# Moving the transpose of y out of the tw ring into the product banks, with new ring sizes and a new schedule for copy, transpose, scale and store

A Trainium2 kernel in raw Bass, reviewed for correctness before it was run.

## The reference

~~~python
import numpy as np
import jax
import jax.numpy as jnp
def _softmax(x, axis=-1):
    return jax.nn.softmax(x, axis=axis)
def _gelu(x):
    return jax.nn.gelu(x, approximate=True)
def _silu(x):
    return jax.nn.silu(x)
def _sigmoid(x):
    return jax.nn.sigmoid(x)
def _layernorm(x, axis=-1, eps=1e-05):
    m = jnp.mean(x, axis=axis, keepdims=True)
    v = jnp.var(x, axis=axis, keepdims=True)
    return (x - m) / jnp.sqrt(v + eps)
def _scatter_add(tgt, idx, src, axis=0):
    return tgt.at[idx].add(src)
def _segment_sum(src, seg, n):
    return jax.ops.segment_sum(src, seg, n)
kernel_name = 'mk_adj_resnorm_d1_adj_r2_8ff179'
def setup_inputs(seed: int=0):
    np.random.seed(seed)
    _w = jnp.asarray
    def _rec_inputs():
        import jax
        import jax.numpy as jnp
        _gk = jax.random.key(seed)
        x = -0.000929 + 1 * jax.random.normal(jax.random.fold_in(_gk, 1), (8, 2048, 64), jnp.float32)
        _w = (1.0 + jnp.arange(2048, dtype=jnp.float32)) ** (-0.5)
        _w = _w / _w.mean()
        _pij = jnp.clip(0.00390625 * _w[:, None] * _w[None, :], 0.0, 1.0)
        _a = jax.random.uniform(jax.random.fold_in(_gk, 2), (8, 2048, 2048)) < _pij
        _a = jnp.logical_or(_a, jnp.eye(2048, dtype=bool))
        _af = _a.astype(jnp.float32)
        _af = _af * jax.random.uniform(jax.random.fold_in(_gk, 3), (8, 2048, 2048), jnp.float32, 0.05, 1)
        adj = _af
        return (x, adj)
    x, adj = _rec_inputs()
    def _L0_gnn_setup():
        import jax, jax.numpy as jnp
        import numpy as np
        B, N, C, R = (4, 2048, 64, 16)
        EPS = 1e-12
        key = jax.random.key(seed)
        k_x, k_w, k_u = jax.random.split(key, 3)
        x = jax.random.normal(k_x, (B, N, C), dtype=jnp.float32)
        W = jax.random.uniform(k_w, (B, N, N), dtype=jnp.float32)
        U = 0.01 * jax.random.normal(k_u, (N, R), dtype=jnp.float32)
        w_scale = jnp.asarray(1.0, dtype=jnp.float32)
        return {'x': x, 'W': W, 'U': U, 'w_scale': w_scale}
    _L0_gnn_all = _L0_gnn_setup()
    _L0_gnn_in = {k: v for k, v in _L0_gnn_all.items() if k in ('U', 'w_scale')}
    del _L0_gnn_all
    return {'x': x, 'adj': adj, 'L0_gnn_U': _L0_gnn_in['U'], 'L0_gnn_w_scale': _L0_gnn_in['w_scale']}
def reference(x, adj, L0_gnn_U, L0_gnn_w_scale):
    import jax
    import jax.numpy as jnp
    def _L0_gnn_ref(x, W, U, w_scale):
        import jax, jax.numpy as jnp
        import numpy as np
        B, N, C, R = (4, 2048, 64, 16)
        EPS = 1e-12
        Ws = 0.5 * (W + jnp.swapaxes(W, -1, -2))
        A = jax.nn.sigmoid(U @ U.T)
        K = Ws * A[None, :, :]
        deg = jnp.maximum(K.sum(axis=-1), EPS)
        d = jax.lax.rsqrt(deg)
        K = K * d[:, :, None] * d[:, None, :]
        return w_scale * jnp.einsum('bnm,bmc->bnc', K, x)
    x = _layernorm(x + _L0_gnn_ref(x, adj, L0_gnn_U, L0_gnn_w_scale), axis=-1)
    return x
_drawn_inputs = setup_inputs
def setup_inputs(seed=0):
    import zlib
    import numpy as np
    out = dict(_drawn_inputs(seed))
    spreads = {}
    factors = {'L0_gnn_U': 64.0}
    for name, (base, spread) in spreads.items():
        noise = np.random.default_rng([zlib.crc32(name.encode()), seed]).standard_normal(out[name].shape)
        drawn = base * np.exp(spread * noise) if base else spread * noise
        out[name] = jnp.asarray(drawn.astype(out[name].dtype))
    for name, factor in factors.items():
        out[name] = (out[name] * factor).astype(out[name].dtype)
    return out
~~~

## The kernel before

This version passed the check below.

~~~python
from contextlib import ExitStack
import numpy as np
import concourse.bass as bass
from concourse import mybir
ALU = mybir.AluOpType
ACT = mybir.ActivationFunctionType
F32 = mybir.dt.float32
F32R = mybir.dt.float32r
AX_X = mybir.AxisListType.X
P = 128
G = 4
UW = G * P
DEG_EPS = 1e-12
LN_EPS = 1e-5
STEPS = [(0, 0), (1, 0), (1, 1), (2, 0), (3, 0), (2, 1), (3, 1), (3, 2), (2, 2), (3, 3)]
FIRST_LOADS = [u for i, j in STEPS for u in (((j, i), (i, j)) if i != j else ((i, j),))]
Z_GROUPS = [(0, G, 4), (G, 2 * G, 6), (2 * G, 3 * G, 8), (3 * G, 4 * G, 9)]
NZ = len(Z_GROUPS)
PAIRS = [((0, 0), (0, 1)), ((0, 2), (0, 3)), ((1, 0), (1, 1)), ((1, 2), (1, 3)),
         ((2, 0), (2, 1)), ((3, 0), (3, 1)), ((2, 2), (2, 3)), ((3, 2), (3, 3))]
PAIR_OF = {u: q for q, pair in enumerate(PAIRS) for u in pair}
Z_OF_PAIR = {0: 0, 2: 1, 4: 2, 5: 3}
LAST_PAIR_OF_Z = [1, 3, 6, 7]
LAST_PAIR_OF_BANK = [5, 7]
LOADS = [(0, 1), (0, 0)] + [u for pair in PAIRS[1:] for u in pair]
def lower_width(step, r):
    i, j = STEPS[step]
    return UW if i != j else P * (r + 1)
def upper_rows(step):
    return G if STEPS[step][0] != STEPS[step][1] else G - 1
LOWER = [(s, r) for s in range(len(STEPS)) for r in range(G)]
UPPER = [(s, r) for s in range(len(STEPS)) for r in range(upper_rows(s))]
NL, NU, NQ = len(LOWER), len(UPPER), len(PAIRS)
RING = 3
UPPERS_TO = [sum(upper_rows(t) for t in range(s + 1)) for s in range(len(STEPS))]
A_AT = [sum(lower_width(*g) for g in LOWER[:n]) for n in range(NL + 1)]
UPPER_LAG = 2
PRODUCT_ROWS = [29, 29, 31, 31, 37, 37, 37, 37, 41, 41, 41, 41, 45, 45, 45, 45, 45, 45, 48, 48, 48, 48, 48, 48, 53, 53, 57, 57, 62, 62, 62, 64]
DEG_ROWS = [25, 34, 40, 43]
Z_ROWS = [26, 37, 43, 45]
KEEP_ROW = 61
SCALE_ROW = 51
COPY_ROWS = [65, 65]
Y_ROW = 70
Y_SCALE_ROWS = [70, 71]
ADD_ROWS = [71, 72, 73, 74]
MEAN_ROW = 76
CENTER_ROWS = [76, 77, 78, 79]
SQUARE_ROW = 80
VAR_ROW = 82
DIVIDE_ROWS = [86, 87, 88, 89]
STORE_PAIR = 4
LN_PARTS = 4
X_AFTER = 9
GATES = 3
OWN = sum(row < NL for row in PRODUCT_ROWS[G - 1::G])
Y_SLOT = Y_ROW % NL
def upper_row_of(s, r):
    return (s + 1) * G + r + UPPER_LAG
def gates_before(row):
    return min(NL, 1 + GATES * row // 2) if row else 0
def due(row, lag, clock):
    return clock == NL * lag + row
LAST_PAIRS = [n for n in PAIRS[OWN:] if n[0][1] == 0] + [n for n in PAIRS[OWN:] if n[0][1] != 0]
LAST_BANK0 = sum(n[0][1] == 0 for n in PAIRS[OWN:])
LAST_Y_CHUNK = 2
def kernel_body(nc, x, adj, u, w_scale, out):
    B, N, C = x.shape
    R = u.shape[1]
    NC = N // P
    NU_SIDE = N // UW
    assert N == NU_SIDE * UW and 2 * C == P and 4 * R <= P and NU_SIDE == 4
    with ExitStack() as ctx:
        def sb(name, shape, dt=F32, scope=ctx):
            return scope.enter_context(nc.sbuf_tensor(name, shape, dt))
        def sem(name):
            return ctx.enter_context(nc.semaphore(name))
        with ExitStack() as early:
            ut_a = sb("ut_a", [P, N], F32R, early)
            ut_b = sb("ut_b", [P, N], F32R, early)
            stack_a = sb("stack_a", [P, NC, P], F32, early)
            stack_b = sb("stack_b", [P, NC, P], F32, early)
        place = [(2, 2), (3, 3), (3, 2), (2, 3)]
        place += [n for n in FIRST_LOADS if n not in place]
        K = {n: sb(f"k_{n[0]}{n[1]}", [P, G, UW]) for n in place}
        A = sb("gate", [P, A_AT[NL]])
        xt = sb("xt", [P, NC, C])
        x_keep = sb("x_keep", [P, NC, C])
        z = sb("z", [P, NC, C])
        h = sb("h", [P, NC, C])
        y_sb = sb("y_sb", [P, 2, UW])
        ident = sb("ident", [P, P])
        deg_parts = sb("deg_parts", [P, NC, 5])
        deg = sb("deg", [P, NC])
        d = sb("d", [P, NC])
        f = sb("f", [P, NC])
        minus_half = sb("minus_half", [P, NC])
        mean = sb("mean", [P, NC])
        var = sb("var", [P, NC])
        rstd = sb("rstd", [P, NC])
        ws = sb("ws", [P, 1])
        u_sb = h[:, :, :].rearrange("p n c -> p (n c)")[:, 0:NC * R].rearrange("p (n r) -> p n r", n=NC)
        tw = ctx.enter_context(nc.psum_tensor("tw", [P, RING, UW], F32))
        kt = ctx.enter_context(nc.psum_tensor("kt", [P, RING, UW], F32))
        yp = ctx.enter_context(nc.psum_tensor("yp", [P, 2, UW], F32))
        y_bank = [(Y_SLOT + k) % RING for k in range(2)]
        def tw_bank(g):
            return (g if g < Y_SLOT else g + 2) % RING
        def h_last(k):
            return K[(1, 0)][:, k, :].rearrange("p (n c) -> p n c", c=C)
        loaded = {n: sem(f"loaded_{n[0]}{n[1]}") for n in LOADS}
        h_moved, ws_loaded, x_loaded = sem("h_moved"), sem("ws_loaded"), sem("x_loaded")
        x_kept = sem("x_kept")
        const_ready, ident_ready = sem("const_ready"), sem("ident_ready")
        high_ready, stack_ready = sem("high_ready"), sem("stack_ready")
        ut_done, ut_copied = sem("ut_done"), sem("ut_copied")
        uu_done, gate_ready = sem("uu_done"), sem("gate_ready")
        tw_done, sum_done, lower_done = sem("tw_done"), sem("sum_done"), sem("lower_done")
        kt_done, upper_done = sem("kt_done"), sem("upper_done")
        deg_summed, deg_ready, d_ready, z_ready = sem("deg_summed"), sem("deg_ready"), sem("d_ready"), sem("z_ready")
        prod_done, y_copied, yt_done = sem("prod_done"), sem("y_copied"), sem("yt_done")
        f_ready, y_scaled, h_ready = sem("f_ready"), sem("y_scaled"), sem("h_ready")
        h_summed, mean_ready, centered, squared = sem("h_summed"), sem("mean_ready"), sem("centered"), sem("squared")
        sq_summed, var_ready, rstd_ready, normed = sem("sq_summed"), sem("var_ready"), sem("rstd_ready"), sem("normed")
        UT_BANKS = [(yp, 0), (yp, 1), (tw, 0), (tw, 1), (tw, 2), (kt, 0), (kt, 1), (kt, 2)]
        first_unit = {m: min(q for q, pair in enumerate(PAIRS) for n in pair if n[1] == m) for m in range(NU_SIDE)}
        last_unit = {m: max(q for q, pair in enumerate(PAIRS) for n in pair if n[1] == m) for m in range(NU_SIDE)}
        def rows_of(t, b):
            return t[b, :, :].rearrange("(n p) c -> p n c", p=P)
        def per_row(v, n0, n1):
            return v[:, n0:n1].unsqueeze(2).broadcast_to([P, n1 - n0, C])
        block = ctx.enter_context(nc.Block())
        @block.sync
        def _(sp):
            def load_unit(b, n):
                i, j = n
                src = adj[b, i * UW:(i + 1) * UW, j * UW:(j + 1) * UW].rearrange("(g p) m -> p g m", p=P)
                sp.dma_start(K[n][:, :, :], src).then_inc(loaded[n], 16)
            sp.dma_start(u_sb, u.rearrange("(n p) r -> p n r", p=P)).then_inc(h_moved, 16)
            for k, n in enumerate(FIRST_LOADS):
                if k == X_AFTER:
                    sp.dma_start(xt[:, :, :], rows_of(x, 0)).then_inc(x_loaded, 16)
                if n in ((3, 2), (2, 3)):
                    sp.wait_ge(ut_done, 8)
                if n in ((2, 2), (3, 3)):
                    sp.wait_ge(uu_done, NL)
                load_unit(0, n)
            def load_pair(b, q):
                sp.wait_ge(prod_done, b * NQ + (q + 1 - NQ))
                for n in (LOADS[0:2] if q == 0 else PAIRS[q]):
                    load_unit(b, n)
            def store(b):
                sp.wait_ge(normed, LN_PARTS * (b + 1))
                sp.dma_start(rows_of(out, b), h[:, :, :]).then_inc(h_moved, 16)
            for q in range(NQ):
                load_pair(1, q)
            with sp.Fori(2, B) as b:
                for q in range(NQ):
                    load_pair(b, q)
                    if q == STORE_PAIR:
                        store(b - 2)
            store(B - 2)
            for k in range(2):
                sp.wait_ge(normed, LN_PARTS * (B - 1) + (k + 1))
                sp.dma_start(rows_of(out, B - 1)[:, 8 * k:8 * k + 8, :], h_last(k)).then_inc(h_moved, 16)
            sp.wait_ge(h_moved, 16 * (B + 2))
        @block.gpsimd
        def _(pool):
            nc.gpsimd.memset(ident[:, :], 0.0).then_inc(const_ready, 1)
            pool.wait_ge(const_ready, 1)
            nc.gpsimd.affine_select(out=ident[:, :], in_=ident[:, :], compare_op=ALU.not_equal, fill=1.0,
                                    base=0, pattern=[[-1, P]], channel_multiplier=1).then_inc(ident_ready, 1)
            nc.gpsimd.memset(minus_half[:, :], -0.5).then_inc(const_ready, 1)
            pool.wait_ge(const_ready, 2)
            def part(k):
                return slice(k * NC // LN_PARTS, (k + 1) * NC // LN_PARTS)
            def add_x(b, k):
                if k == 0:
                    pool.wait_ge(x_kept, b + 1)
                pool.wait_ge(y_scaled, 2 * b + (2 * k // LN_PARTS + 1))
                nc.gpsimd.tensor_tensor(h[:, part(k), :], h[:, part(k), :], x_keep[:, part(k), :],
                                        ALU.add).then_inc(h_ready, 1)
            def center(b, k):
                if k == 0:
                    pool.wait_ge(mean_ready, b + 1)
                nc.gpsimd.tensor_tensor(h[:, part(k), :], h[:, part(k), :],
                                        per_row(mean, part(k).start, part(k).stop),
                                        ALU.add).then_inc(centered, 1)
            def spread(b):
                pool.wait_ge(var_ready, b + 1)
                nc.gpsimd.tensor_tensor(rstd[:, :], var[:, :], minus_half[:, :], ALU.pow).then_inc(rstd_ready, 1)
            def divide(b, k):
                if k == 0:
                    pool.wait_ge(rstd_ready, b + 1)
                nc.gpsimd.tensor_tensor(h[:, part(k), :], h[:, part(k), :],
                                        per_row(rstd, part(k).start, part(k).stop),
                                        ALU.mult).then_inc(normed, 1)
            def degrees(b, k):
                pool.wait_ge(deg_ready, NZ * b + (k + 1))
                s = slice(*Z_GROUPS[k][:2])
                nc.gpsimd.tensor_tensor(d[:, s], deg[:, s], minus_half[:, s], ALU.pow).then_inc(d_ready, 1)
            def beside_row(b, row):
                pool.wait_ge(lower_done, b * NL + row)
            def beside(b, row, lag):
                for k in range(NZ):
                    if due(row, lag, DEG_ROWS[k]):
                        degrees(b, k)
                for k in range(LN_PARTS):
                    if due(row, lag, ADD_ROWS[k]):
                        beside_row(b + lag, row)
                        add_x(b, k)
                    if due(row, lag, CENTER_ROWS[k]):
                        beside_row(b + lag, row)
                        center(b, k)
                    if due(row, lag, DIVIDE_ROWS[k]):
                        beside_row(b + lag, row)
                        divide(b, k)
                if due(row, lag, VAR_ROW):
                    spread(b)
            def steps(b, lags):
                for row in range(NL):
                    for lag in range(lags - 1, -1, -1):
                        beside(b - lag, row, lag)
            steps(0, 1)
            steps(1, 2)
            with pool.Fori(2, B) as b:
                steps(b, 3)
            for k in range(NZ):
                if DEG_ROWS[k] >= NL:
                    degrees(B - 1, k)
            for k in range(LN_PARTS):
                if ADD_ROWS[k] >= 2 * NL:
                    add_x(B - 2, k)
            for k in range(LN_PARTS):
                if CENTER_ROWS[k] >= 2 * NL:
                    center(B - 2, k)
            if VAR_ROW >= 2 * NL:
                spread(B - 2)
            for k in range(LN_PARTS):
                if DIVIDE_ROWS[k] >= 2 * NL:
                    divide(B - 2, k)
            pool.wait_ge(normed, LN_PARTS * (B - 1))
            for k in range(2):
                pool.wait_ge(var_ready, B - 1 + (k + 1))
                s = slice(8 * k, 8 * k + 8)
                nc.gpsimd.tensor_tensor(rstd[:, s], var[:, s], minus_half[:, s], ALU.pow).then_inc(rstd_ready, 1)
        @block.tensor
        def _(pe):
            def bank_free(b, place, first, b_of_y):
                before = place - RING
                if before in (Y_SLOT, Y_SLOT + 1):
                    if b_of_y is not None:
                        pe.wait_ge(y_scaled, 2 * b_of_y + (before - Y_SLOT + 1))
                elif before >= 0 or not first:
                    pe.wait_ge(sum_done, b * NL + (before + 1 if before < Y_SLOT else before - 1))
            def transpose_adjacency(b, s, r, first, b_of_y):
                i, j = STEPS[s]
                g = s * G + r
                if r == 0:
                    pe.wait_ge(loaded[(j, i)], b * 16 + 16)
                bank_free(b, g if g < Y_SLOT else g + 2, first, b_of_y)
                for c in range(lower_width(s, r) // P):
                    t = pe.transpose(tw[:, tw_bank(g), c * P:(c + 1) * P], K[(j, i)][:, c, r * P:(r + 1) * P],
                                     ident[:, :])
                t.then_inc(tw_done, 1)
            def transpose_rows(b, s, r, first):
                i, j = STEPS[s]
                g = UPPER.index((s, r))
                if r == 0:
                    pe.wait_ge(lower_done, b * NL + G * (s + 1))
                if not first or g >= RING:
                    pe.wait_ge(upper_done, b * NU + (g + 1 - RING))
                chunks = range(G) if i != j else range(r + 1, G)
                for k, c in enumerate(chunks):
                    t = pe.transpose(kt[:, g % RING, k * P:(k + 1) * P], K[(i, j)][:, c, r * P:(r + 1) * P],
                                     ident[:, :])
                t.then_inc(kt_done, 1)
            def product(b, q, c, first):
                if c == 0:
                    if q in Z_OF_PAIR:
                        pe.wait_ge(z_ready, NZ * b + (Z_OF_PAIR[q] + 1))
                    if q == 0 and first:
                        pe.wait_ge(gate_ready, NL)
                    elif q < 2 and not first:
                        pe.wait_ge(y_copied, 2 * b + (q - 1))
                for n, m in PAIRS[q]:
                    at = (m % 2) * C
                    t = pe.matmul(yp[at:at + C, m // 2, :], z[:, n * G + c, :], K[(n, m)][:, c, :],
                                  start=(q == first_unit[m] and c == 0), stop=(q == last_unit[m] and c == G - 1))
                if c == G - 1:
                    t.then_inc(prod_done, 1)
            def transpose_last_y(k):
                pe.wait_ge(y_copied, 2 * B - 2 + (k + 1))
                if k == 0:
                    pe.wait_ge(y_scaled, 2 * B - 2)
                for c in range(G):
                    t = pe.transpose(tw[:, y_bank[k], c * P:(c + 1) * P], K[(0, 0)][:, k, c * P:(c + 1) * P],
                                     ident[:, :])
                t.then_inc(yt_done, 1)
            def transpose_y(b, ending=False):
                for k in range(2):
                    pe.wait_ge(y_copied, 2 * b + (k + 1))
                    if not ending:
                        bank_free(b + Y_ROW // NL, Y_SLOT + k, False, None)
                    elif k == 0:
                        pe.wait_ge(sum_done, B * NL)
                    for c in range(G):
                        t = pe.transpose(tw[:, y_bank[k], c * P:(c + 1) * P], y_sb[:, k, c * P:(c + 1) * P], ident[:, :])
                    t.then_inc(yt_done, 1)
            def outer_product(g):
                s, r = LOWER[g]
                i, j = STEPS[s]
                if g >= 2:
                    pe.wait_ge(gate_ready, g - 1)
                w = lower_width(s, r)
                pe.matmul(yp[:, g % 2, 0:w], ut_a[:, (i * G + r) * P:(i * G + r + 1) * P],
                          ut_b[:, j * UW:j * UW + w], start=True, stop=True).then_inc(uu_done, 1)
            def products_at(b, row, lag, first):
                for at in range(NQ * G):
                    if due(row, lag, PRODUCT_ROWS[at]):
                        product(b, at // G, at % G, first)
            def uppers_at(b, row, lag, first):
                for up in UPPER:
                    if due(row, lag, upper_row_of(*up)):
                        transpose_rows(b, *up, first)
            def steps(b, lags):
                b_of_y = b - Y_ROW // NL if lags > Y_ROW // NL else None
                for row in range(NL):
                    if row == Y_SLOT and b_of_y is not None:
                        transpose_y(b_of_y)
                    transpose_adjacency(b, *LOWER[row], lags == 1, b_of_y)
                    if lags == 1:
                        for g in range(gates_before(row), gates_before(row + 1)):
                            outer_product(g)
                    for lag in range(lags - 1, -1, -1):
                        products_at(b - lag, row, lag, lags - lag == 1)
                    for lag in range(lags - 1, -1, -1):
                        uppers_at(b - lag, row, lag, lags - lag == 1)
            pe.wait_ge(ident_ready, 1)
            for k, (dst, bank) in enumerate(UT_BANKS):
                if k < 2:
                    pe.wait_ge(stack_ready, k + 1)
                src = (stack_a, stack_b)[k % 2]
                for n in range(G):
                    t = pe.transpose(dst[:, bank, n * P:(n + 1) * P], src[:, G * (k // 2) + n, :], ident[:, :])
                t.then_inc(ut_done, 1)
            pe.wait_ge(ut_copied, 8)
            steps(0, 1)
            steps(1, 2)
            with pe.Fori(2, B) as b:
                steps(b, 3)
            for row in range(NL):
                uppers_at(B - 1, row, 1, False)
            if Y_ROW >= 2 * NL:
                transpose_y(B - 2, ending=True)
            for q, pair in enumerate(LAST_PAIRS):
                if pair in PAIRS and PAIRS.index(pair) in Z_OF_PAIR:
                    pe.wait_ge(z_ready, NZ * (B - 1) + (Z_OF_PAIR[PAIRS.index(pair)] + 1))
                for c in range(G):
                    if q == LAST_BANK0 and c == LAST_Y_CHUNK:
                        transpose_last_y(0)
                    for n, m in pair:
                        at = (m % 2) * C
                        t = pe.matmul(yp[at:at + C, m // 2, :], z[:, n * G + c, :], K[(n, m)][:, c, :],
                                      start=False, stop=(q in (LAST_BANK0 - 1, NQ - OWN - 1) and c == G - 1))
                t.then_inc(prod_done, 1)
            transpose_last_y(1)
        @block.scalar
        def _(act):
            def gate_row(g):
                w = lower_width(*LOWER[g])
                act.wait_ge(uu_done, g + 1)
                nc.scalar.activation(A[:, A_AT[g]:A_AT[g] + w], yp[:, g % 2, 0:w],
                                     ACT.Sigmoid).then_inc(gate_ready, 1)
            def upper_row(b, s, r):
                i, j = STEPS[s]
                g = UPPER.index((s, r))
                c0, part = (0, i) if i != j else (P * (r + 1), 4)
                n = j * G + r
                act.wait_ge(kt_done, b * NU + (g + 1))
                nc.scalar.activation(K[(j, i)][:, r, c0:UW], kt[:, g % RING, 0:UW - c0], ACT.Copy,
                                     accum_out=deg_parts[:, n, part:part + 1]).then_inc(upper_done, 1)
            def copy_y(b, k, first):
                act.wait_ge(prod_done, b * NQ + (LAST_PAIR_OF_BANK[k] + 1))
                if not first:
                    act.wait_ge(sq_summed, b)
                nc.scalar.activation(y_sb[:, k, :], yp[:, k, :], ACT.Copy).then_inc(y_copied, 1)
            def square(b):
                act.wait_ge(centered, LN_PARTS * (b + 1))
                nc.scalar.activation(y_sb[:, :, :].rearrange("p k w -> p (k w)"),
                                     h[:, :, :].rearrange("p n c -> p (n c)"), ACT.Square).then_inc(squared, 1)
            def keep_x(b, first):
                act.wait_ge(x_loaded, b * 16 + 16)
                if not first:
                    act.wait_ge(h_ready, LN_PARTS * b)
                nc.scalar.activation(x_keep[:, :, :].rearrange("p n c -> p (n c)"),
                                     xt[:, :, :].rearrange("p n c -> p (n c)"), ACT.Copy).then_inc(x_kept, 1)
            def load_x(b):
                act.dma_start(xt[:, :, :], rows_of(x, b)).then_inc(x_loaded, 16)
            def uppers_at(b, row, lag):
                for up in UPPER:
                    if due(row, lag, upper_row_of(*up)):
                        upper_row(b, *up)
            def beside(b, row, lag, first):
                if due(row, lag, KEEP_ROW):
                    keep_x(b, first)
                    act.wait_ge(z_ready, NZ * (b + 1))
                    act.wait_ge(x_kept, b + 1)
                    load_x(b + 1)
                for k in range(2):
                    if due(row, lag, COPY_ROWS[k]):
                        copy_y(b, k, first)
                if due(row, lag, SQUARE_ROW):
                    square(b)
            def steps(b, lags):
                for row in range(NL):
                    if lags == 1:
                        for g in range(gates_before(row), gates_before(row + 1)):
                            gate_row(g)
                    for lag in range(lags - 1, -1, -1):
                        uppers_at(b - lag, row, lag)
                    for lag in range(lags - 1, -1, -1):
                        beside(b - lag, row, lag, lags - lag == 1)
            act.dma_start(ws[:, :], w_scale.partition_broadcast(P)).then_inc(ws_loaded, 16)
            for k in range(4):
                act.wait_ge(ut_done, 2 * k + 2)
                src, bank = UT_BANKS[2 * k + 1]
                nc.scalar.activation(ut_b[:, k * UW:(k + 1) * UW], src[:, bank, :], ACT.Copy).then_inc(ut_copied, 1)
            steps(0, 1)
            steps(1, 2)
            with act.Fori(2, B) as b:
                steps(b, 3)
            for row in range(NL):
                uppers_at(B - 1, row, 1)
            if SQUARE_ROW >= 2 * NL:
                square(B - 2)
            for k in range(2):
                act.wait_ge(prod_done, B * NQ - (len(LAST_PAIRS) - LAST_BANK0 if k == 0 else 0))
                nc.scalar.activation(K[(0, 0)][:, k, :], yp[:, k, :], ACT.Copy).then_inc(y_copied, 1)
                act.wait_ge(centered, LN_PARTS * (B - 1) + (k + 1))
                nc.scalar.activation(K[(0, 1)][:, k, :], K[(1, 0)][:, k, :], ACT.Square).then_inc(squared, 1)
        @block.vector
        def _(dve):
            def add_row(b, g):
                s, r = LOWER[g]
                w = lower_width(s, r)
                row = K[STEPS[s]][:, r, 0:w]
                if r == 0:
                    dve.wait_ge(loaded[STEPS[s]], b * 16 + 16)
                dve.wait_ge(tw_done, b * NL + (g + 1))
                nc.vector.tensor_tensor(row, tw[:, tw_bank(g), 0:w], row, ALU.add).then_inc(sum_done, 1)
            def gate_product(b, g, first):
                s, r = LOWER[g]
                i, j = STEPS[s]
                w = lower_width(s, r)
                row = K[(i, j)][:, r, 0:w]
                if first:
                    dve.wait_ge(gate_ready, g + 1)
                dve.wait_ge(sum_done, b * NL + (g + 1))
                nc.vector.tensor_tensor_reduce(row, row, A[:, A_AT[g]:A_AT[g] + w], 1.0, 0.0, ALU.mult, ALU.add,
                                               deg_parts[:, i * G + r, j:j + 1]).then_inc(lower_done, 1)
            def sum_degrees(b, k):
                n0, n1, top = Z_GROUPS[k]
                dve.wait_ge(lower_done, b * NL + G * (top + 1))
                dve.wait_ge(upper_done, b * NU + UPPERS_TO[top])
                nc.vector.tensor_reduce(deg[:, n0:n1], deg_parts[:, n0:n1, :], AX_X, ALU.add).then_inc(deg_summed, 1)
                dve.wait_ge(deg_summed, NZ * b + (k + 1))
                nc.vector.tensor_scalar(deg[:, n0:n1], deg[:, n0:n1], 0.5, DEG_EPS, ALU.mult,
                                        ALU.max).then_inc(deg_ready, 1)
            def make_z(b, k, first):
                n0, n1, _ = Z_GROUPS[k]
                dve.wait_ge(d_ready, NZ * b + (k + 1))
                dve.wait_ge(x_loaded, b * 16 + 16)
                if not first:
                    dve.wait_ge(prod_done, b * NQ + (LAST_PAIR_OF_Z[k] + 1 - NQ))
                nc.vector.tensor_tensor(z[:, n0:n1, :], xt[:, n0:n1, :], per_row(d, n0, n1),
                                        ALU.mult).then_inc(z_ready, 1)
            def scale(b):
                dve.wait_ge(d_ready, NZ * b + NZ)
                nc.vector.tensor_scalar(f[:, :], d[:, :], ws[:, 0:1], 0.5, ALU.mult, ALU.mult).then_inc(f_ready, 1)
            def scale_y(b, k):
                if k == 0:
                    dve.wait_ge(f_ready, b + 1)
                    dve.wait_ge(h_moved, b * 16 + 16)
                dve.wait_ge(yt_done, 2 * b + (k + 1))
                src = tw[:, y_bank[k], :].rearrange("p (c half e) -> p half c e", c=G, half=2)
                fk = f[:, 8 * k:8 * k + 8].rearrange("p (half c) -> p half c", half=2).unsqueeze(3)
                dst = h[:, 8 * k:8 * k + 8, :].rearrange("p (half c) e -> p half c e", half=2)
                nc.vector.tensor_tensor(dst, src, fk.broadcast_to([P, 2, G, C]),
                                        ALU.mult).then_inc(y_scaled, 1)
            def row_mean(b):
                dve.wait_ge(h_ready, LN_PARTS * (b + 1))
                nc.vector.tensor_reduce(mean[:, :], h[:, :, :], AX_X, ALU.add).then_inc(h_summed, 1)
                dve.wait_ge(h_summed, b + 1)
                nc.vector.tensor_scalar(mean[:, :], mean[:, :], -1.0 / C, None, ALU.mult).then_inc(mean_ready, 1)
            def row_var(b):
                dve.wait_ge(squared, b + 1)
                nc.vector.tensor_reduce(var[:, :], y_sb[:, :, :].rearrange("p k (n c) -> p (k n) c", c=C), AX_X,
                                        ALU.add).then_inc(sq_summed, 1)
                dve.wait_ge(sq_summed, b + 1)
                nc.vector.tensor_scalar(var[:, :], var[:, :], 1.0 / C, LN_EPS, ALU.mult,
                                        ALU.add).then_inc(var_ready, 1)
            def beside(b, row, lag, first):
                for k in range(2):
                    if due(row, lag, Y_SCALE_ROWS[k]):
                        scale_y(b, k)
                if due(row, lag, MEAN_ROW):
                    row_mean(b)
                if due(row, lag, VAR_ROW):
                    row_var(b)
                for k in range(NZ):
                    if due(row, lag, DEG_ROWS[k]):
                        sum_degrees(b, k)
                    if due(row, lag, Z_ROWS[k]):
                        make_z(b, k, first)
                if due(row, lag, SCALE_ROW):
                    scale(b)
            def steps(b, lags):
                for g in range(NL):
                    add_row(b, g)
                    if g:
                        gate_product(b, g - 1, lags == 1)
                    elif lags > 1:
                        gate_product(b - 1, NL - 1, lags == 2)
                    for lag in range(lags - 1, -1, -1):
                        beside(b - lag, g, lag, lags - lag == 1)
            def finish_last(k):
                s, hk, done = slice(8 * k, 8 * k + 8), h_last(k), B - 1 + (k + 1)
                parts_done = LN_PARTS * (B - 1) + (k + 1)
                dve.wait_ge(yt_done, 2 * B - 2 + (k + 1))
                src = tw[:, y_bank[k], :].rearrange("p (c half e) -> p half c e", c=G, half=2)
                fk = f[:, s].rearrange("p (half c) -> p half c", half=2).unsqueeze(3)
                nc.vector.tensor_tensor(hk.rearrange("p (half c) e -> p half c e", half=2), src,
                                        fk.broadcast_to([P, 2, G, C]), ALU.mult).then_inc(y_scaled, 1)
                dve.wait_ge(y_scaled, 2 * B - 2 + (k + 1))
                nc.vector.tensor_tensor(hk, hk, xt[:, s, :], ALU.add).then_inc(h_ready, 1)
                dve.wait_ge(h_ready, parts_done)
                if k == 0:
                    dve.wait_ge(centered, LN_PARTS * (B - 1))
                nc.vector.tensor_reduce(mean[:, s], hk, AX_X, ALU.add).then_inc(h_summed, 1)
                dve.wait_ge(h_summed, done)
                nc.vector.tensor_scalar(mean[:, s], mean[:, s], -1.0 / C, None, ALU.mult).then_inc(mean_ready, 1)
                dve.wait_ge(mean_ready, done)
                nc.vector.tensor_tensor(hk, hk, per_row(mean, 8 * k, 8 * k + 8), ALU.add).then_inc(centered, 1)
                dve.wait_ge(squared, done)
                if k == 0:
                    dve.wait_ge(rstd_ready, B - 1)
                nc.vector.tensor_reduce(var[:, s], K[(0, 1)][:, k, :].rearrange("p (n c) -> p n c", c=C), AX_X,
                                        ALU.add).then_inc(sq_summed, 1)
                dve.wait_ge(sq_summed, done)
                nc.vector.tensor_scalar(var[:, s], var[:, s], 1.0 / C, LN_EPS, ALU.mult,
                                        ALU.add).then_inc(var_ready, 1)
                dve.wait_ge(rstd_ready, done)
                nc.vector.tensor_tensor(hk, hk, per_row(rstd, 8 * k, 8 * k + 8), ALU.mult).then_inc(normed, 1)
            nc.vector.memset(deg_parts[:, :, :], 0.0)
            nc.vector.memset(stack_a[:, :, 4 * R:P], 0.0)
            nc.vector.memset(stack_b[:, :, 4 * R:P], 0.0)
            dve.wait_ge(h_moved, 16)
            for part, t in ((0, stack_a), (2, stack_a), (0, stack_b), (1, stack_b)):
                last = nc.vector.tensor_copy(t[:, :, part * R:(part + 1) * R].bitcast(F32R), u_sb)
            last.then_inc(high_ready, 1)
            dve.wait_ge(high_ready, 1)
            high = stack_a[:, :, 0:R]
            for t, parts in ((stack_a, (1, 3)), (stack_b, (2, 3))):
                for part in parts:
                    last = nc.vector.tensor_tensor(t[:, :, part * R:(part + 1) * R], u_sb, high, ALU.subtract)
                last.then_inc(stack_ready, 1)
            for k in range(4):
                dve.wait_ge(ut_done, 2 * k + 1)
                src, bank = UT_BANKS[2 * k]
                nc.vector.tensor_copy(ut_a[:, k * UW:(k + 1) * UW], src[:, bank, :]).then_inc(ut_copied, 1)
            dve.wait_ge(ws_loaded, 16)
            steps(0, 1)
            steps(1, 2)
            with dve.Fori(2, B) as b:
                steps(b, 3)
            gate_product(B - 1, NL - 1, False)
            for k in range(NZ):
                if DEG_ROWS[k] >= NL:
                    sum_degrees(B - 1, k)
                if Z_ROWS[k] >= NL:
                    make_z(B - 1, k, False)
            for k in range(2):
                if Y_SCALE_ROWS[k] >= 2 * NL:
                    scale_y(B - 2, k)
            if MEAN_ROW >= 2 * NL:
                row_mean(B - 2)
            if VAR_ROW >= 2 * NL:
                row_var(B - 2)
            scale(B - 1)
            dve.wait_ge(f_ready, B)
            for k in range(2):
                finish_last(k)
_INS = ["x", "adj", "L0_gnn_U", "L0_gnn_w_scale"]
def kernel(**inputs):
    import concourse.bacc as bacc
    from concourse.bass_utils import run_bass_kernel_spmd
    nc = bacc.Bacc("TRN2", target_bir_lowering=False, num_devices=1, dynamic_dma_scratch_size=4096)
    arrays, args = {}, []
    for name in _INS:
        a = np.ascontiguousarray(inputs[name])
        if a.ndim == 0:
            a = a.reshape(1)
        arrays[f"in_{name}_dram"] = a
        args.append(nc.dram_tensor(f"in_{name}_dram", a.shape, mybir.dt.from_np(a.dtype), kind="ExternalInput").ap())
    shape = inputs["x"].shape
    args.append(nc.dram_tensor("out_dram", shape, mybir.dt.from_np(np.dtype("float32")), kind="ExternalOutput").ap())
    kernel_body(nc, *args)
    result = run_bass_kernel_spmd(nc, [arrays], core_ids=[0])
    return result.results[0]["out_dram"]
~~~

## The change

The transposed product y no longer borrows two slots of the adjacency ring. Each half is copied to `y_sb`, transposed back into the `yp` bank it came from, scaled from there, and the bank is then released to the next batch's products. This leaves `tw` as a plain ring of four banks, with `kt` at two. The copy, transpose and scale of the first half move earlier, and the store of an earlier batch moves behind the load of pair 6.

~~~diff
--- before.py
+++ after.py
@@ -30,32 +30,31 @@
     return G if STEPS[step][0] != STEPS[step][1] else G - 1
 LOWER = [(s, r) for s in range(len(STEPS)) for r in range(G)]
 UPPER = [(s, r) for s in range(len(STEPS)) for r in range(upper_rows(s))]
 NL, NU, NQ = len(LOWER), len(UPPER), len(PAIRS)
-RING = 3
+TW_RING, KT_RING = 4, 2
 UPPERS_TO = [sum(upper_rows(t) for t in range(s + 1)) for s in range(len(STEPS))]
 A_AT = [sum(lower_width(*g) for g in LOWER[:n]) for n in range(NL + 1)]
 UPPER_LAG = 2
 PRODUCT_ROWS = [29, 29, 31, 31, 37, 37, 37, 37, 41, 41, 41, 41, 45, 45, 45, 45, 45, 45, 48, 48, 48, 48, 48, 48, 53, 53, 57, 57, 62, 62, 62, 64]
 DEG_ROWS = [25, 34, 40, 43]
 Z_ROWS = [26, 37, 43, 45]
 KEEP_ROW = 61
 SCALE_ROW = 51
-COPY_ROWS = [65, 65]
-Y_ROW = 70
-Y_SCALE_ROWS = [70, 71]
+COPY_ROWS = [58, 65]
+Y_ROWS = [64, 67]
+Y_SCALE_ROWS = [64, 67]
 ADD_ROWS = [71, 72, 73, 74]
 MEAN_ROW = 76
 CENTER_ROWS = [76, 77, 78, 79]
 SQUARE_ROW = 80
 VAR_ROW = 82
 DIVIDE_ROWS = [86, 87, 88, 89]
-STORE_PAIR = 4
+STORE_PAIR = 6
 LN_PARTS = 4
 X_AFTER = 9
 GATES = 3
 OWN = sum(row < NL for row in PRODUCT_ROWS[G - 1::G])
-Y_SLOT = Y_ROW % NL
 def upper_row_of(s, r):
     return (s + 1) * G + r + UPPER_LAG
 def gates_before(row):
     return min(NL, 1 + GATES * row // 2) if row else 0
@@ -99,14 +98,13 @@
         var = sb("var", [P, NC])
         rstd = sb("rstd", [P, NC])
         ws = sb("ws", [P, 1])
         u_sb = h[:, :, :].rearrange("p n c -> p (n c)")[:, 0:NC * R].rearrange("p (n r) -> p n r", n=NC)
-        tw = ctx.enter_context(nc.psum_tensor("tw", [P, RING, UW], F32))
-        kt = ctx.enter_context(nc.psum_tensor("kt", [P, RING, UW], F32))
+        tw = ctx.enter_context(nc.psum_tensor("tw", [P, TW_RING, UW], F32))
+        kt = ctx.enter_context(nc.psum_tensor("kt", [P, KT_RING, UW], F32))
         yp = ctx.enter_context(nc.psum_tensor("yp", [P, 2, UW], F32))
-        y_bank = [(Y_SLOT + k) % RING for k in range(2)]
-        def tw_bank(g):
-            return (g if g < Y_SLOT else g + 2) % RING
+        tw_bank = [g % TW_RING for g in range(NL)]
+        assert NL % TW_RING == 0 and NU % KT_RING == 0
         def h_last(k):
             return K[(1, 0)][:, k, :].rearrange("p (n c) -> p n c", c=C)
         loaded = {n: sem(f"loaded_{n[0]}{n[1]}") for n in LOADS}
         h_moved, ws_loaded, x_loaded = sem("h_moved"), sem("ws_loaded"), sem("x_loaded")
@@ -121,9 +119,9 @@
         prod_done, y_copied, yt_done = sem("prod_done"), sem("y_copied"), sem("yt_done")
         f_ready, y_scaled, h_ready = sem("f_ready"), sem("y_scaled"), sem("h_ready")
         h_summed, mean_ready, centered, squared = sem("h_summed"), sem("mean_ready"), sem("centered"), sem("squared")
         sq_summed, var_ready, rstd_ready, normed = sem("sq_summed"), sem("var_ready"), sem("rstd_ready"), sem("normed")
-        UT_BANKS = [(yp, 0), (yp, 1), (tw, 0), (tw, 1), (tw, 2), (kt, 0), (kt, 1), (kt, 2)]
+        UT_BANKS = [(yp, 0), (yp, 1), (tw, 0), (tw, 1), (tw, 2), (tw, 3), (kt, 0), (kt, 1)]
         first_unit = {m: min(q for q, pair in enumerate(PAIRS) for n in pair if n[1] == m) for m in range(NU_SIDE)}
         last_unit = {m: max(q for q, pair in enumerate(PAIRS) for n in pair if n[1] == m) for m in range(NU_SIDE)}
         def rows_of(t, b):
             return t[b, :, :].rearrange("(n p) c -> p n c", p=P)
@@ -245,35 +243,35 @@
                 s = slice(8 * k, 8 * k + 8)
                 nc.gpsimd.tensor_tensor(rstd[:, s], var[:, s], minus_half[:, s], ALU.pow).then_inc(rstd_ready, 1)
         @block.tensor
         def _(pe):
-            def bank_free(b, place, first, b_of_y):
-                before = place - RING
-                if before in (Y_SLOT, Y_SLOT + 1):
-                    if b_of_y is not None:
-                        pe.wait_ge(y_scaled, 2 * b_of_y + (before - Y_SLOT + 1))
-                elif before >= 0 or not first:
-                    pe.wait_ge(sum_done, b * NL + (before + 1 if before < Y_SLOT else before - 1))
-            def transpose_adjacency(b, s, r, first, b_of_y):
+            def bank_free(b, g, first):
+                before = [n for n in range(g) if tw_bank[n] == tw_bank[g]]
+                if before:
+                    pe.wait_ge(sum_done, b * NL + (before[-1] + 1))
+                elif not first:
+                    last = max(n for n in range(NL) if tw_bank[n] == tw_bank[g])
+                    pe.wait_ge(sum_done, b * NL + (last + 1 - NL))
+            def transpose_adjacency(b, s, r, first):
                 i, j = STEPS[s]
                 g = s * G + r
                 if r == 0:
                     pe.wait_ge(loaded[(j, i)], b * 16 + 16)
-                bank_free(b, g if g < Y_SLOT else g + 2, first, b_of_y)
+                bank_free(b, g, first)
                 for c in range(lower_width(s, r) // P):
-                    t = pe.transpose(tw[:, tw_bank(g), c * P:(c + 1) * P], K[(j, i)][:, c, r * P:(r + 1) * P],
+                    t = pe.transpose(tw[:, tw_bank[g], c * P:(c + 1) * P], K[(j, i)][:, c, r * P:(r + 1) * P],
                                      ident[:, :])
                 t.then_inc(tw_done, 1)
             def transpose_rows(b, s, r, first):
                 i, j = STEPS[s]
                 g = UPPER.index((s, r))
                 if r == 0:
                     pe.wait_ge(lower_done, b * NL + G * (s + 1))
-                if not first or g >= RING:
-                    pe.wait_ge(upper_done, b * NU + (g + 1 - RING))
+                if not first or g >= KT_RING:
+                    pe.wait_ge(upper_done, b * NU + (g + 1 - KT_RING))
                 chunks = range(G) if i != j else range(r + 1, G)
                 for k, c in enumerate(chunks):
-                    t = pe.transpose(kt[:, g % RING, k * P:(k + 1) * P], K[(i, j)][:, c, r * P:(r + 1) * P],
+                    t = pe.transpose(kt[:, g % KT_RING, k * P:(k + 1) * P], K[(i, j)][:, c, r * P:(r + 1) * P],
                                      ident[:, :])
                 t.then_inc(kt_done, 1)
             def product(b, q, c, first):
                 if c == 0:
@@ -281,9 +279,9 @@
                         pe.wait_ge(z_ready, NZ * b + (Z_OF_PAIR[q] + 1))
                     if q == 0 and first:
                         pe.wait_ge(gate_ready, NL)
                     elif q < 2 and not first:
-                        pe.wait_ge(y_copied, 2 * b + (q - 1))
+                        pe.wait_ge(y_scaled, 2 * b + (q - 1))
                 for n, m in PAIRS[q]:
                     at = (m % 2) * C
                     t = pe.matmul(yp[at:at + C, m // 2, :], z[:, n * G + c, :], K[(n, m)][:, c, :],
                                   start=(q == first_unit[m] and c == 0), stop=(q == last_unit[m] and c == G - 1))
@@ -291,23 +289,18 @@
                     t.then_inc(prod_done, 1)
             def transpose_last_y(k):
                 pe.wait_ge(y_copied, 2 * B - 2 + (k + 1))
                 if k == 0:
-                    pe.wait_ge(y_scaled, 2 * B - 2)
+                    pe.wait_ge(sum_done, B * NL)
                 for c in range(G):
-                    t = pe.transpose(tw[:, y_bank[k], c * P:(c + 1) * P], K[(0, 0)][:, k, c * P:(c + 1) * P],
+                    t = pe.transpose(tw[:, k, c * P:(c + 1) * P], K[(0, 0)][:, k, c * P:(c + 1) * P],
                                      ident[:, :])
                 t.then_inc(yt_done, 1)
-            def transpose_y(b, ending=False):
-                for k in range(2):
-                    pe.wait_ge(y_copied, 2 * b + (k + 1))
-                    if not ending:
-                        bank_free(b + Y_ROW // NL, Y_SLOT + k, False, None)
-                    elif k == 0:
-                        pe.wait_ge(sum_done, B * NL)
-                    for c in range(G):
-                        t = pe.transpose(tw[:, y_bank[k], c * P:(c + 1) * P], y_sb[:, k, c * P:(c + 1) * P], ident[:, :])
-                    t.then_inc(yt_done, 1)
+            def transpose_y(b, k):
+                pe.wait_ge(y_copied, 2 * b + (k + 1))
+                for c in range(G):
+                    t = pe.transpose(yp[:, k, c * P:(c + 1) * P], y_sb[:, k, c * P:(c + 1) * P], ident[:, :])
+                t.then_inc(yt_done, 1)
             def outer_product(g):
                 s, r = LOWER[g]
                 i, j = STEPS[s]
                 if g >= 2:
@@ -323,13 +316,14 @@
                 for up in UPPER:
                     if due(row, lag, upper_row_of(*up)):
                         transpose_rows(b, *up, first)
             def steps(b, lags):
-                b_of_y = b - Y_ROW // NL if lags > Y_ROW // NL else None
                 for row in range(NL):
-                    if row == Y_SLOT and b_of_y is not None:
-                        transpose_y(b_of_y)
-                    transpose_adjacency(b, *LOWER[row], lags == 1, b_of_y)
+                    transpose_adjacency(b, *LOWER[row], lags == 1)
+                    for lag in range(lags):
+                        for k in range(2):
+                            if due(row, lag, Y_ROWS[k]):
+                                transpose_y(b - lag, k)
                     if lags == 1:
                         for g in range(gates_before(row), gates_before(row + 1)):
                             outer_product(g)
                     for lag in range(lags - 1, -1, -1):
@@ -350,10 +344,8 @@
             with pe.Fori(2, B) as b:
                 steps(b, 3)
             for row in range(NL):
                 uppers_at(B - 1, row, 1, False)
-            if Y_ROW >= 2 * NL:
-                transpose_y(B - 2, ending=True)
             for q, pair in enumerate(LAST_PAIRS):
                 if pair in PAIRS and PAIRS.index(pair) in Z_OF_PAIR:
                     pe.wait_ge(z_ready, NZ * (B - 1) + (Z_OF_PAIR[PAIRS.index(pair)] + 1))
                 for c in range(G):
@@ -377,9 +369,9 @@
                 g = UPPER.index((s, r))
                 c0, part = (0, i) if i != j else (P * (r + 1), 4)
                 n = j * G + r
                 act.wait_ge(kt_done, b * NU + (g + 1))
-                nc.scalar.activation(K[(j, i)][:, r, c0:UW], kt[:, g % RING, 0:UW - c0], ACT.Copy,
+                nc.scalar.activation(K[(j, i)][:, r, c0:UW], kt[:, g % KT_RING, 0:UW - c0], ACT.Copy,
                                      accum_out=deg_parts[:, n, part:part + 1]).then_inc(upper_done, 1)
             def copy_y(b, k, first):
                 act.wait_ge(prod_done, b * NQ + (LAST_PAIR_OF_BANK[k] + 1))
                 if not first:
@@ -447,9 +439,9 @@
                 row = K[STEPS[s]][:, r, 0:w]
                 if r == 0:
                     dve.wait_ge(loaded[STEPS[s]], b * 16 + 16)
                 dve.wait_ge(tw_done, b * NL + (g + 1))
-                nc.vector.tensor_tensor(row, tw[:, tw_bank(g), 0:w], row, ALU.add).then_inc(sum_done, 1)
+                nc.vector.tensor_tensor(row, tw[:, tw_bank[g], 0:w], row, ALU.add).then_inc(sum_done, 1)
             def gate_product(b, g, first):
                 s, r = LOWER[g]
                 i, j = STEPS[s]
                 w = lower_width(s, r)
@@ -482,9 +474,9 @@
                 if k == 0:
                     dve.wait_ge(f_ready, b + 1)
                     dve.wait_ge(h_moved, b * 16 + 16)
                 dve.wait_ge(yt_done, 2 * b + (k + 1))
-                src = tw[:, y_bank[k], :].rearrange("p (c half e) -> p half c e", c=G, half=2)
+                src = yp[:, k, :].rearrange("p (c half e) -> p half c e", c=G, half=2)
                 fk = f[:, 8 * k:8 * k + 8].rearrange("p (half c) -> p half c", half=2).unsqueeze(3)
                 dst = h[:, 8 * k:8 * k + 8, :].rearrange("p (half c) e -> p half c e", half=2)
                 nc.vector.tensor_tensor(dst, src, fk.broadcast_to([P, 2, G, C]),
                                         ALU.mult).then_inc(y_scaled, 1)
@@ -527,9 +519,9 @@
             def finish_last(k):
                 s, hk, done = slice(8 * k, 8 * k + 8), h_last(k), B - 1 + (k + 1)
                 parts_done = LN_PARTS * (B - 1) + (k + 1)
                 dve.wait_ge(yt_done, 2 * B - 2 + (k + 1))
-                src = tw[:, y_bank[k], :].rearrange("p (c half e) -> p half c e", c=G, half=2)
+                src = tw[:, k, :].rearrange("p (c half e) -> p half c e", c=G, half=2)
                 fk = f[:, s].rearrange("p (half c) -> p half c", half=2).unsqueeze(3)
                 nc.vector.tensor_tensor(hk.rearrange("p (half c) e -> p half c e", half=2), src,
                                         fk.broadcast_to([P, 2, G, C]), ALU.mult).then_inc(y_scaled, 1)
                 dve.wait_ge(y_scaled, 2 * B - 2 + (k + 1))
~~~

## The check

The check is the build for the chip, then a run in the instruction-level simulator with its race detector on. The run must end, and the outputs must be finite and agree with the reference within bounds. The ways it can end:

A. it passes
B. a data race: two accesses to the same memory (SBUF, PSUM or DRAM) that nothing orders, a PSUM bank conflict among them
C. a semaphore race: a wait that different increments can meet, or an increment or clear that is not ordered with a wait and can change what the wait sees
D. deadlock or hang: instructions wait on each other for ever, whether the build finds the cycle, the simulator stops, or the run times out
E. NaN or inf turns up in an output or on the way
F. wrong values: finite, but they differ from the reference by more than the check allows
G. a read of memory that was never written or still holds another tile's data, or an access out of bounds
H. the build refuses the kernel: no space, an operand or instruction that the hardware rules do not allow, or a check of the builder such as low-precision accumulation
I. the chip stops the program with an error

## The review, before the run

Constants: B=8, NL=40, NU=36, NQ=8, OWN=2. PSUM use is tw 4 + kt 2 + yp 2 = 8 banks, which fits exactly.

**yp, the riskiest area.** Each bank now has four uses per batch.
- Bank 0 takes pairs 0, 2, 4, 5, and pair 5 ends at clock 48. `copy_y(b,0)` at clock 58 waits for `prod_done` 8b+6.
- `transpose_y(b,0)` at clock 64 waits for `y_copied` 2b+1. `scale_y` waits for `yt_done` 2b+1.
- The next batch's q=0 product, at row 29, waits for `y_scaled` 2(b+1)-1 = 2b+1.
- Bank 1: pair 7 ends at clock 64, the copy is at 65, and transpose and scale are at 67. The next q=1 at row 37 waits for `y_scaled` 2b+2. Pairs 2 to 7 follow in PE order.
- The written bits are cleared per bank and quadrant. The transposes into bank 0 run while bank 1's sums are still open, but bank 0's groups stopped at pair 5. Bank 1's transposes follow pair 7. The next products begin with `start=True`.
- For batch B-1 no transpose enters `yp` between q=0/q=1 and the closing `start=False` matmuls. B-2's transposes run at rows 24 and 27 of the same trip, before row 29.

**tw ring.** Slot g waits for `sum_done` 40b+g-3. On wrap, `last + 1 - NL` gives the same number for g=0..3. The first trip is covered by `ut_copied` 8. The end transposes use banks 0 and 1 after `sum_done` B*NL. The dropped `y_scaled` 2B-2 wait was already met by PE at q=1 of batch B-1. Looser spacing exposes no SBUF race, because `add_row` still waits for its own `tw_done`.

**kt ring.** The wait is `upper_done` 36b+g-1, the count after slot g-2. 36 is even, so parity holds over batches. ACT reads the same `g % KT_RING`.

**UT_BANKS.** Eight distinct banks. The even entries go to DVE and the odd ones to ACT, behind the same `ut_done` counts.

**y_sb.** The earlier copy at row 18 waits for `sq_summed` b. `row_var(b-1)` signals that at row 2 of the same trip. `square(b)` waits for `centered`, which depends on the scale and so on both transposes.

**h and the store.** `scale_y(b,0)` at DVE row 24 waits for `h_moved` 16(b+1), meaning store(b-1). SP issues that store in trip b+1 after `load_pair(b+1,6)`, which needs pair 6 of b (PE row 17), and after `normed` 4b (Pool rows 6 to 9). None of these needs DVE beyond about row 17, so the later `STORE_PAIR` closes no cycle. Only one h store is in flight at a time. The final `h_moved` total of 16(B+2) is unchanged.

**Deadlock at rows 24 to 29.**
- DVE row 24 needs PE's row 24 transpose, which needs ACT row 18, which needs PE row 8 and DVE row 2.
- DVE row 27 needs PE row 27, then ACT row 25, then pair 7 at PE row 24.
- While DVE waits at row 24 it has already done add 24 and gate 23. PE can therefore reach row 27 (`sum_done` 24) and the row 26 upper transpose (`lower_done` 24).
- PE row 29 then needs DVE rows 24 and 26, both reachable.
- Pair 7's reload, needed by DVE row 28, follows PE row 24 and the store. No cycle exists.

**Layout and build.** The transposed content is the same as before, so the `"p (c half e) -> p half c e"` view still fits. Scale has one PSUM input. No use of `RING`, `Y_ROW`, `Y_SLOT` or `y_bank` remains, and `tw_bank` is indexed as a list everywhere. Both ring asserts hold. The arithmetic is unchanged.

**Least trusted place:** the hand-over of `yp` from scale to the next batch's products, together with the store wait at row 24. Both are closed by the `y_scaled` and `h_moved` counts.

Chances: A 90%, B 3%, C 1%, D 3%, E 0.5%, F 1.5%, G 0.5%, H 0.5%, I 0%.

Forecast: A

## The result

The version passed the check. It also gave the right result on a Trainium2 chip.

## Why

The version passed the simulator check with its race detector on, and it gave the right result on a Trainium2 chip. No run with a part left out is shown, so every slip named below is read from the code and was not run.

**The `yp` banks.** Each bank is now written by products, copied by ACT, written by transposes, read by DVE and then given to the next batch.
- Bank 0's last pair is pair 5, at clock 48. ACT copies at clock 58 behind `prod_done` 8b+6.
- The transposes at clock 64 wait on `pe.wait_ge(y_copied, 2 * b + (k + 1))`. DVE waits on `dve.wait_ge(yt_done, 2 * b + (k + 1))`.
- The next batch's first products wait on `pe.wait_ge(y_scaled, 2 * b + (q - 1))`. For batch b+1 this is 2b+1 at q=0 and 2b+2 at q=1, the counts left by the two scales of batch b.
- Had this line stayed on `y_copied`, the hand-over of bank 0 would have rested on the row placement: PE's row 29 transposes wait for `sum_done` of add 25, and that add follows `scale_y` of DVE row 24 in DVE's order. With the scale at row 25 or later that wait would not cover it (not run).

**The schedule that goes with that wait.** Pair 0 of batch b+1 stands at PE row 29, ahead of the adjacency transposes of row 30. The scales stand at DVE rows 24 and 27.
- Had the scales stayed at clocks 70 and 71, DVE would meet `add_row` 30 before `scale_y`.
- That add waits for the row 30 transposes, which stand behind the row 29 product on PE. The product waits for the scale, so the two engines would wait on each other (not run).
- With rows 24 and 27, the adds and gates ahead of each scale on DVE belong to that row or an earlier one. The degree sum of row 25 and the `make_z` of row 26 also stand ahead of the second scale, and they need PE's uppers up to row 25 and Pool's degrees, nothing behind the row 29 product. PE reaches row 27 with `sum_done` 24 and row 26's uppers with `lower_done` 24. Add 23 and gate 23 supply both, and neither stands behind the row 24 scale.

**Accumulation.** While bank 0 receives its transposes at PE row 24, bank 1's sums are still open, since pair 7's last chunk comes later in that row. The Trainium skill's PSUM page puts the reach of a written-bit clear at one bank and the quadrants written, so bank 1 keeps its sums. Each new group begins with `start=(q == first_unit[m] and c == 0)`. For batch B-1 the transposes of B-2 fall at rows 24 and 27 of the last trip, before its own products at row 29. None enters `yp` between those and the closing `start=False` matmuls, because `transpose_last_y` writes `tw`.

**The rings.** For `tw`, `bank_free` gives `sum_done` 40b+g-3 both inside a trip and across the wrap. For `kt`, the wait is `upper_done` 36b+g-1. `NU % KT_RING == 0` keeps slot and bank in step from batch to batch. The three tensors use 4+2+2 banks, all eight. `UT_BANKS` had to drop `(kt, 2)`, which no longer exists, and it names eight distinct banks.

**`y_sb` and `h`.** The earlier copy at ACT row 18 waits on `sq_summed` b, signalled at DVE row 2 of that trip. `scale_y(b, 0)` waits for `h_moved` 16(b+1), which is store(b-1). That store now stands after `load_pair(b+1, 6)`, and that load needs pair 6 of batch b at PE row 17. DVE's wait is at row 24, so the store can go first.

The evidence does not settle how much slack the new rows leave, nor whether the kernel became faster. It also does not show which of these waits ever actually holds an engine back.

## On a chip

The check counts a PSUM bank conflict as a race and reported none. The Trainium skill's PSUM page says that on the chip such a collision raises an error and can return wrong data. The code orders each `yp`, `tw` and `kt` bank hand-over by a semaphore, and here the run on the chip gave the right result; timing is shown by nothing.

## The review in hindsight

The forecast of A was right. The deciding step was the bank-by-bank chain through `yp`, ending with "The next batch's q=0 product, at row 29, waits for `y_scaled` 2(b+1)-1 = 2b+1", joined to the row count that puts the scales at DVE rows 24 and 27. The review counted both the safety of the hand-over and its freedom from a cycle, and the second part matters because the new wait is stricter than the old one.

One step was thin. "Looser spacing exposes no SBUF race, because `add_row` still waits for its own `tw_done`" does not work out the diagonal steps, where transposes and adds touch the same `K` tensor. There, row r's add writes chunk r in columns up to block r, and a later row's transposes read that chunk only in higher column blocks. The claim therefore holds, but the columns had to be counted to close it.

The bound "None of these needs DVE beyond about row 17" is loose, but on the safe side.

## What to carry to other kernels

When a buffer gains another use before it is handed on, move the next writer's wait to the last reader's semaphore and work out the count for the first, middle and last trips. Then place both sides of the stricter wait in each engine's program order, because a wait that removes a race can close a cycle if the signal stands behind work that needs the waiter. When ring sizes change, recompute the wrap count and the remainder per trip, and look for every other list that names the old banks.
